# A change to a kernel

A Trainium2 kernel in raw Bass. Each change is traced through the code before it is run; then its result is given, and at the end why.

## The inputs

From the reference program:

~~~python
kernel_name = 'mk_audio_tower_d1_tok_audfeat256_r4_011a84'
~~~

The reference program's inputs, by name, type and shape:

~~~text
x: float32 [8, 375, 64]
L0_tok_l_in_w: float32 [192, 64]
L0_tok_l_in_b: float32 [192]
L0_tok_l_out_w: float32 [64, 64]
L0_tok_l_out_b: float32 [64]
L0_tok_ln1_g: float32 [64]
L0_tok_ln1_b: float32 [64]
L0_tok_ff_w1: float32 [256, 64]
L0_tok_ff_b1: float32 [256]
L0_tok_ff_w2: float32 [64, 256]
L0_tok_ff_b2: float32 [64]
L0_tok_ln2_g: float32 [64]
L0_tok_ln2_b: float32 [64]
L0_tok_m_in_w: float32 [192, 64]
L0_tok_m_in_b: float32 [192]
L0_tok_m_out_w: float32 [64, 64]
L0_tok_m_out_b: float32 [64]
L0_attn_W_Q: float32 [64, 64]
L0_attn_W_K: float32 [64, 64]
L0_attn_W_V: float32 [64, 64]
L0_ffn_Wq_pk: float32 [64, 512]
L0_ffn_pk_keys: float32 [2, 64, 8, 32]
L0_ffn_Wq: float32 [64, 512]
L0_ffn_keys_table: float32 [32768, 64]
L0_ffn_values_table: float32 [32768, 64]
L0_ffn_Wo: float32 [512, 64]
~~~

## The kernel

This version passes the check below. Parts that the changes do not touch are left out, as marked.

~~~python
from contextlib import ExitStack
import concourse.bass as bass
from concourse import mybir
import numpy as np
ALU = mybir.AluOpType
ACT = mybir.ActivationFunctionType
AX = mybir.AxisListType
F32 = mybir.dt.float32
F32R = mybir.dt.float32r
F16 = mybir.dt.float16
BF16 = mybir.dt.bfloat16
B, L, D = 8, 375, 64
NPAIR = B // 2
KSIZE = 32
LOUT = L - KSIZE + 1
NF = L // 2 + 1
S = NF + 1
XCH = 3
XROWS = L // XCH
H = 8
# ... lines 21 to 23 left out
TT = ((0, 128), (128, 128), (256, 88))
NT = len(TT)
DFF = 4 * D
NKEY = 64
TOPK = 16
DKEY = 32
NCH = NKEY * NKEY // 128
NCAND = 100
NEG = -3.0e38
FAR = -30000.0
# ... lines 34 to 48 left out
BIAS = {n: i for i, n in enumerate(("bq1", "bk1", "bv1", "bo1", "g1", "b1", "fb1a", "fb1b", "fb2", "g2", "b2",
                                    "bq2", "bk2", "bv2", "bo2"))}
NBIAS = len(BIAS)
def audio_tower(nc, consts, xrows, xcols, weights, biases, pkw, wq, wo, tables, out):
    with ExitStack() as ctx:
        def sb(name, shape, dt=F32):
            return ctx.enter_context(nc.sbuf_tensor(name, shape, dt))
        ps = ctx.enter_context(nc.psum_tensor("ps", [128, 8, 512], F32))
# ... lines 57 to 59 left out
        def const(name):
            return cst[:, CONST[name][0]:CONST[name][1]]
        def weight(name):
            return wts[:, WT[name][0]:WT[name][1]]
        def bias(name):
# ... lines 65 to 71 stand in the diff
        retention_and_keys(nc, ps, hT, x2T, epst, cst, const, weight, wf, sel, eyeb, causb, wq, wo, tables, out)
def token_mixer(nc, ps, hT, const, weight, bias, epst, cst, wts, bia, consts, xrows, xcols, weights, biases,
                pkw, wf, sel, eyeb, causb):
    with ExitStack() as ctx:
        def sb(name, shape, dt=F32):
            return ctx.enter_context(nc.sbuf_tensor(name, shape, dt))
        def sem(name):
            return ctx.enter_context(nc.semaphore(name))
        pkw_sb = sb("pkw_sb", [DKEY, 2, H, 128])
        s_load, wf_zeroed, wf_mm, wf_ready, cast_done = sem("s_load"), sem("wf_zeroed"), sem("wf_mm"), sem("wf_ready"), sem("cast_done")
        xr = sb("xr", [XROWS, XCH, B * D])
# ... lines 83 to 89 left out
        qz = sb("qz", [128, 2, H, S])
# ... lines 91 to 93 left out
        heads = sb("heads", [128, H])
# ... lines 95 to 135 left out
        two = [slice(0, 2), slice(2, 4)]
        def bank2(b, width=S):
            return ps[:, b, 0:2 * width].rearrange("p (a s) -> p a s", a=2)
        with nc.Block() as block:
# ... lines 140 to 155 left out
            def _(pool):
# ... lines 157 to 167 left out
                def feed_values(p):
                    for kt, (k0, kn) in enumerate(QT):
# ... lines 170 to 174 left out
                def divide_by_sums(p, qt):
# ... lines 176 to 178 left out
                    for g in range(4):
                        hf, at = g % 2, 32 * g
                        a = nc.gpsimd.tensor_tensor(oT[at:at + 32, p, q0:q0 + m], oz[at:at + 32, qt, hf, 0:m], rz[at:at + 32, qt, 0:m], ALU.mult)
# ... lines 182 to 188 left out
                        pool.wait_ge(pv_done, 8 * p + 1)
                        feed_values(p + 1)
                    for qt in range(2):
                        divide_by_sums(p, qt)
# ... lines 193 to 199 stand in the diff
            @block.tensor
            def _(pe):
                def layer_norm(k, x, ready, n_ready, n):
                    for g in range(2):
                        pe.wait_ge(ready, n_ready + g)
                        nc.tensor.matmul(ps[:, g, 0:2 * S], const("mean"), x[:, two[g], :], start=True, stop=True).then_inc(mean_mm, 1)
                    for g in range(2):
                        pe.wait_ge(sqr_done, 2 * k + g + 1)
                        nc.tensor.matmul(ps[:, 2 + g, 0:2 * S], const("mean"), sqr[:, two[g], :], start=True, stop=True).then_inc(var_mm, 1)
# ... lines 209 to 211 left out
                for p in range(NPAIR):
                    for c in range(XCH):
                        mm = nc.tensor.matmul(ps[:, p, 0:2 * NF], xr[:, c, 128 * p:128 * p + 128],
                                              const("dft")[0:XROWS, 2 * NF * c:2 * NF * (c + 1)],
# ... lines 216 to 230 left out
                def scores(k):
# ... lines 232 to 234 left out
                    for hf in range(2):
                        for b2 in range(2):
                            rows = slice(64 * b2, 64 * b2 + 64)
# ... lines 238 to 288 left out
                for g in range(2):
# ... lines 290 to 294 left out
                    nc.tensor.matmul(ps[:, g, 0:2 * S], const("mean"), x1[:, two[g], :], start=True, stop=True).then_inc(mean_mm, 1)
                    if g == 0:
                        keep_busy(5, 3)
                for g in range(2):
                    pe.wait_ge(sqr_done, g + 1)
                    nc.tensor.matmul(ps[:, 2 + g, 0:2 * S], const("mean"), sqr[:, two[g], :], start=True, stop=True).then_inc(var_mm, 1)
# ... lines 301 to 335 left out
                    mm = nc.tensor.transpose(ps[0:kn, 2 + kt, 0:128], s2[:, k0:k0 + kn], const("eye"))
# ... lines 337 to 353 left out
            def _(act):
# ... lines 355 to 390 left out
                def invert_sums(p, qt):
                    m = QT[qt][1]
                    act.wait_ge(oz_ready, 2 * p + (qt + 2))
                    for g in range(4):
                        hf, at, sums = g % 2, 32 * g, 32 * (g + 1 - 2 * (g % 2))
# ... lines 396 to 432 left out
                for k in range(2):
                    act.wait_ge(wf_mm, k + 1)
                    fused = ps[0:64, k, :].rearrange("p (h x) -> p h x", h=H)
                    nc.scalar.activation(wf[0:64, 0, 0:H, k, :], fused, ACT.Copy).then_inc(wf_ready, 1)
                    nc.scalar.activation(wf[64:128, 1, 0:H, k, :], fused, ACT.Copy).then_inc(wf_ready, 1)
            @block.vector
            def _(dve):
                V = nc.vector
                def centre_tokens(k, g):
                    dve.wait_ge(mean_mm, 2 * k + g + 1)
                    V.tensor_tensor(cen[:, two[g], :], x1[:, two[g], :], bank2(g), ALU.subtract).then_inc(cen_done, 1)
                def scale_tokens(k, gain, shift):
                    for g in range(2):
# ... lines 446 to 448 left out
                        V.tensor_scalar(x1[:, two[g], :], sqr[:, two[g], :], shift, None, ALU.add).then_inc(ln_done, 1)
# ... lines 450 to 453 left out
                V.memset(wf[0:64, 0, H, :, :], 0.0).then_inc(wf_zeroed, 1)
                V.memset(wf[0:64, 1, :, :, :], 0.0).then_inc(wf_zeroed, 1)
                V.memset(wf[64:128, 1, H, :, :], 0.0).then_inc(wf_zeroed, 1)
                for p in range(NPAIR):
                    dve.wait_ge(sq_done, p + 1)
                    V.tensor_tensor(amp[:, p, :], sq[:, p, 0:NF], sq[:, p, NF:2 * NF], ALU.add).then_inc(power_done, 1)
# ... lines 460 to 462 left out
                V.tensor_tensor(src[:, :, :], src[:, :, :], const("pe")[:, None, :].to_broadcast([128, NPAIR, S]), ALU.add).then_inc(src_done, 1)
                dve.wait_ge(s_w, 32)
                for g in range(2):
                    dve.wait_ge(qk_mm, 3 + g)
                    V.tensor_scalar(kT[:, two[g], :], bank2(6 + g), bias("bk1"), None, ALU.add).then_inc(k_ready, 1)
                dve.wait_ge(bo_mm, 1)
                V.tensor_scalar(bo[:, :], ps[:, 3, 400:401], bias("bo1"), None, ALU.add).then_inc(bo_ready, 1)
                def row_max(k, t):
                    n = QT[t // 4][1]
                    dve.wait_ge(score_done, k + 1)
                    V.tensor_reduce(negmax[0:n, t % 2, :].rearrange("p (b h) -> p b h", b=2),
                                    ps[0:n, 2 * (t % 2):2 * (t % 2) + 2, 0:2 * S].rearrange("p b (h k) -> p b h k", h=2),
                                    AX.X, ALU.max, negate=True).then_inc(max_done, 1)
                def mask_queries(par, p, hf):
                    q = qT[:, p:p + 1, :]
                    V.tensor_tensor(qz[:, par, 4 * hf:4 * hf + 4, :], q.to_broadcast([128, 4, S]),
                                    heads[:, 4 * hf:4 * hf + 4, None].to_broadcast([128, 4, S]), ALU.mult).then_inc(qz_ready, 1)
# ... lines 480 to 484 left out
                V.tensor_tensor(heads[:, :], const("batch_head")[:, 0:H], const("batch_head")[:, H:2 * H], ALU.add).then_inc(heads_step, 1)
# ... lines 486 to 506 left out
                for g in range(2):
                    dve.wait_ge(proj_mm, g + 1)
                    V.scalar_tensor_tensor(x1[:, two[g], :], bank2(4 + g), bo[:, :], src[:, two[g], :], ALU.add, ALU.add).then_inc(res_done, 1)
# ... lines 510 to 512 left out
                for g in range(2):
                    dve.wait_ge(ff2_mm, 2 * g + 2)
                    V.scalar_tensor_tensor(x1[:, two[g], :], bank2(4 + g), bias("fb2"), x1[:, two[g], :], ALU.add, ALU.add).then_inc(res_done, 1)
# ... lines 516 to 519 left out
                V.tensor_scalar(q2[:, :], ps[:, 6, 0:NPAIR], bias("bq2"), None, ALU.add).then_inc(q2_ready, 1)
                dve.wait_ge(q2_ready, 1)
                dve.wait_ge(zero_done, 3)
                V.tensor_tensor(q2z[:, :, 0:2 * H], q2[:, :, None].to_broadcast([128, NPAIR, 2 * H]),
                                const("batch_head")[:, None, :].to_broadcast([128, NPAIR, 2 * H]), ALU.mult).then_inc(q2z_ready, 1)
                dve.wait_ge(s2_mm, 1)
                V.tensor_reduce(m2[:, 0:1], ps[:, 7, 0:S], AX.X, ALU.max, negate=True).then_inc(soft2, 1)
# ... lines 527 to 536 left out
                V.tensor_tensor(om[:, :, :], ps[:, 5, 0:2 * H * NPAIR].rearrange("p (a h) -> p a h", a=NPAIR),
                                const("batch_head")[:, None, :].to_broadcast([128, NPAIR, 2 * H]), ALU.mult).then_inc(om_done, 1)
                dve.wait_ge(om_done, 1)
                V.tensor_reduce(o2[:, :], om[:, :, :], AX.X, ALU.add).then_inc(o2_ready, 1)
                dve.wait_ge(o2_ready, 1)
                V.tensor_scalar(o2[:, :], o2[:, :], bias("bv2"), None, ALU.add).then_inc(o2_ready, 1)
                dve.wait_ge(tau_mm, 1)
                V.tensor_scalar(sp[:, 0, :], ps[:, 2, 0:NPAIR], bias("bo2"), None, ALU.add).then_inc(plus_done, 1)
# ... lines 545 to 547 left out
                V.scalar_tensor_tensor(sp[:, 2, :], sp[:, 1, :], 2.0, sp[:, 0, :], ALU.mult, ALU.subtract).then_inc(plus_done, 1)
                dve.wait_ge(plus_done, 5)
                V.tensor_tensor(sp[:, 5, :], sp[:, 4, :], sp[:, 1, :], ALU.add).then_inc(plus_done, 1)
# ... lines 551 to 554 left out
                for k in range(5):
# ... lines 556 to 559 left out
                    if k == 0:
                        V.tensor_scalar(tsum[:, 0, :], tau[:, 0, :], 1.0, None, ALU.add).then_inc(tsum_step, 1)
                    else:
                        dve.wait_ge(tsum_step, k)
                        V.scalar_tensor_tensor(tsum[:, k, :], tau[:, k, :], 1.0, tsum[:, k - 1, :], ALU.add, ALU.mult).then_inc(tsum_step, 1)
# ... lines 565 to 568 left out
                    for p in range(NPAIR):
                        V.scalar_tensor_tensor(win[:, k % 2, p, 0:width], frm[:, p, 0:width], tau[:, k, p:p + 1],
                                               frm[:, p, n:n + width], ALU.mult, ALU.add).then_inc(win_step, 1)
# ... lines 572 to 577 left out
def retention_and_keys(nc, ps, hT, x2T, epst, cst, const, weight, wf, sel, eyeb, causb, wq, wo, tables, out):
    with ExitStack() as ctx:
        def sb(name, shape, dt=F32):
            return ctx.enter_context(nc.sbuf_tensor("k_" + name, shape, dt))
# ... lines 582 to 594 stand in the diff
        tab = sb("tab", [128, 2, NCH, 128])
        tab_high = sb("tab_high", [128, 2, 2 * NSPLIT, 128], F32R)
        tab_low = sb("tab_low", [128, 2, 2 * NSPLIT, 128], F32R)
        wqh = sb("wqh", [128, 2, 128])
        wos = sb("wos", [128, H, D])
        y = sb("y", [128, B, NT, D])
        xs = sb("xs", [64, 2, LOUT])
        sS = sb("sS", [128, NT, 2, NKEY])
# ... lines 603 to 606 left out
        fin = sb("fin", [128, NT, TOPK])
        small = sb("small", [128, 5, NT])
        MX, AM, FLOOR, DT, EDT = range(5)
        off = sb("off", [128, NT])
# ... lines 611 to 620 stand in the diff
        gains = sb("gains", [128, LOUT])
        kv = sb("kv", [128, LOUT])
        vw = sb("vw", [128, NT, D])
        qT = sb("qT", [128, 2, LOUT])
# ... lines 625 to 629 left out
        PT = cst[:, CONST["sel"][0]:CONST["sel"][0] + NT * LOUT].rearrange("p (t s) -> p t s", t=NT)
        def pairs_of(t):
            return t.rearrange("p r k s -> p (r k) s")
        cen, sqr, rstd, rcos = [pairs_of(W[:, 2 * k:2 * k + 2, :, :]) for k in range(4)]
        raw = W[:, 0:4, :, :].rearrange("p (w r) k s -> p w (r k) s", w=2)
        spare = tab[:, 1, :, :].rearrange("p c d -> p (c d)")
# ... lines 636 to 638 left out
        dec = [t.rearrange("p (b n) -> p b n", b=2) for t in (spare[:, 2 * NPAIR * LOUT:2 * NPAIR * LOUT + 1296],
                                                              cst[:, CONST["sel"][0]:CONST["sel"][0] + 1296])]
        s_tab, tab_high_ready, tab_low_ready = [sem("s_tab0"), sem("s_tab1")], sem("tab_high_ready"), sem("tab_low_ready")
# ... lines 642 to 653 left out
        a_ready, clamped, low_step, high_ready, x_even, x_odd = (
            sem("a_ready"), sem("clamped"), sem("low_step"), sem("high_ready"), sem("x_even"), sem("x_odd"))
# ... lines 656 to 666 left out
        def wait_alone(eng, s, value):
            eng.wait_ge(s, value)
            eng.sem_inc(passed, 1)
        def split_at(d):
            return SPLITS.index(d)
        def split_before(d, back):
            k = split_at(d) - back
            return SPLITS[k] if k >= 0 else SPLITS[k + NSPLIT] - NDC
        def part_of(t, slot, pair, half):
            if isinstance(pair, int):
# ... lines 677 to 687 stand in the diff
            return ((MID0, NT * 128), (MID0, NT * 128 + 64), (MID1, LOUT))[t]
        def sim_bank(n):
            return 5 if isinstance(n, int) and n == 0 else MID0
        def rounds(eng, body):
            with eng.Fori(0, H // 2) as hh:
                for slot in range(2):
                    body.head(hh, slot)
                    with eng.Fori(0, NPAIR) as pair:
                        for par in range(2):
                            g = hh * 8 + pair + 4 * slot
                            i = hh * 16 + pair * 2 + (8 * slot + par)
                            body.item(i, slot, par, g, pair)
        with nc.Block() as block:
            @block.sync
# ... lines 702 to 712 stand in the diff
                    sync.sem_inc(s, n)
                load(0, 0)
                sync.dma_start(wos[0:64, :, :], wo).then_inc(s_wo, 16)
                sync.wait_ge(ln_done, NPAIR + 2)
                for par in range(2):
                    sync.dma_start(xs[:, par, :], x2T[64 * par:64 * par + 64, 1, :]).then_inc(xs_ready, 16)
                sync.wait_ge(zeroed, 9)
# ... lines 720 to 730 stand in the diff
                    @staticmethod
                    def head(hh, slot):
                        wait_alone(sync, main_done, hh * (16 * NDC) + (8 * NDC * slot + ahead(main_done)))
                        wait_alone(sync, q_mm, hh * 8 + (4 * slot + ahead(q_mm)))
                        load(1 - slot, (hh * 2 + (slot + 1)) % H)
                    @staticmethod
                    def item(i, slot, par, g, pair):
                        turn_scores(i + 1, 1 - par)
                        if par == 1:
                            wait_alone(sync, sim_mm, i + 3)
                            for b in range(2):
                                sync.dma_start(xs[:, b, :], x2T[64 * b:64 * b + 64, bass.ds((pair + 2) % NPAIR, 1), :].rearrange("p a s -> p (a s)")).then_inc(xs_ready, 16)
                        if par == 0:
                            wait_alone(sync, s_mm, i + 1)
                            wait_alone(sync, qs_ready, g + 1)
                            sync.dma_start(qT[64:128, 1, :], qs[:, :]).then_inc(q_second, 16)
                rounds(sync, Body)
# ... lines 748 to 754 stand in the diff
                eye = const("eye")
                for p in range(NPAIR):
                    nc.tensor.matmul(ps[:, p, 0:LOUT], const("mean"), hT[:, p, :], start=True, stop=True).then_inc(mean_mm, 1)
                for p in range(NPAIR):
                    pe.wait_ge(sqr_done, p + 1)
                    nc.tensor.matmul(ps[:, 4 + p, 0:LOUT], const("mean"), sqr[:, p, :], start=True, stop=True).then_inc(var_mm, 1)
                def second_mean(p):
# ... lines 762 to 764 left out
                    nc.tensor.matmul(ps[:, 4, 0:LOUT], const("mean"), hT[:, p, :], start=True, stop=True).then_inc(mean_mm, 1)
                def second_variance(p):
# ... lines 767 to 771 left out
                    nc.tensor.matmul(ps[:, 5, 0:LOUT], const("mean"), sqr[:, p, :], start=True, stop=True).then_inc(var_mm, 1)
# ... lines 773 to 790 left out
                def retention_scores(p):
# ... lines 792 to 795 left out
                    for t, (t0, n) in enumerate(TT):
                        if p > 0 and t < 2:
                            pe.wait_ge(dec_ready, 2 * NT * (p - 1) + (2, 6)[t])
                        for b2 in range(2):
                            rows = slice(64 * b2, 64 * b2 + 64)
# ... lines 801 to 804 left out
                def mix(p):
                    if p >= 2:
                        pe.wait_ge(ret_done, p - 1)
                    for t, (t0, n) in enumerate(TT):
# ... lines 809 to 823 left out
                def first_similarities(n):
                    for t, (t0, m) in enumerate(TT):
                        mm = mm_(ps[0:m, sim_bank(n), 128 * t:128 * t + 128], x2T[:, 0, t0:t0 + m], wf[:, n, 0, :, :], start=True, stop=True)
# ... lines 827 to 854 stand in the diff
                    pe.wait_ge(y_done, i + ahead(y_done))
                    pe.wait_ge(gain_ready, i + ahead(gain_ready))
                    for t, (t0, m) in enumerate(TT):
                        mm = tr_(ps[:, MID1, t0:t0 + m], gain[0:m, pj, t:t + 1].to_broadcast([m, 128]), eye[0:m, 0:m])
                    mm.then_inc(gains_mm, 1)
                def queries(i, slot, pair, pj):
                    wait_alone(pe, kv_ready, i + 1)
                    mm_(ps[:, 4 + pj, 0:LOUT], wqh[:, slot, :], x2T[:, bass.ds(pair, 1), :].rearrange("p a s -> p (a s)"),
                        start=True, stop=True).then_inc(q_mm, 1)
                def project_values(t, head):
                    t0, m = TT[t]
                    bank, c0 = value_area(t)
                    rhs = wos[0:64, head, :] if isinstance(head, int) else wos[0:64, bass.ds(head, 1), :].rearrange("p a d -> p (a d)")
                    return mm_(ps[0:m, bank, c0:c0 + 64], kv[0:64, t0:t0 + m], rhs, start=(bank == MID0), stop=(bank == MID0))
                def causal_mask(t, pj):
                    t0, m = TT[t]
                    bank, c0 = score_area(t, pj)
                    mm_(ps[0:m, bank, c0:c0 + t0 + m], eyeb[0:m, 0:m], causb[0:m, 256 - t0:256 + m], start=(t != 1), stop=False)
                def key_scores(t, pj):
                    t0, m = TT[t]
                    bank, c0 = score_area(t, pj)
                    return mm_(ps[0:m, bank, c0:c0 + t0 + m], qT[64:128, pj, t0:t0 + m], kv[64:128, 0:t0 + m], start=False, stop=(t > 0))
                def similarities(t, par, head):
# ... lines 878 to 880 left out
                def attention_scores(i, pj, pairs, head, following=None):
# ... lines 882 to 895 left out
                    project_values(2, head).then_inc(last_mm, 1)
                    key_scores(1, pj)
                    project_values(0, head)
                    project_values(1, head).then_inc(vw_mm, 1)
# ... lines 900 to 934 left out
                for t, (t0, m) in enumerate(TT):
                    for p in range(NPAIR):
                        mm = tr_(ps[0:m, t, 128 * p:128 * p + 128], hT[:, p, t0:t0 + m], eye)
# ... lines 938 to 946 left out
                pe.wait_ge(y_ready0, NT)
                pe.wait_ge(x_even, 48)
                for d in range(LEAD):
# ... lines 950 to 963 stand in the diff
                        nj = 1 - par
                        for d in range(NDC):
                            pe.wait_ge(w_done, i * NDC + (d + LEAD - 1))
                            if d + LEAD < NDC:
                                log_weights(i, par, d + LEAD)
                            else:
# ... lines 970 to 976 stand in the diff
                                spread_gains(i, nj)
                            if d == 5:
                                if par == 0:
                                    queries(i, slot, pair, nj)
# ... lines 981 to 987 left out
                n = H * B
                spread_gains(n, 1)
                attention_scores(n, 1, H * NPAIR, H - 1)
# ... lines 991 to 993 left out
            def _(act):
# ... lines 995 to 1014 left out
                for t, (t0, n) in enumerate(TT):
                    act.wait_ge(v_mm, t + 1)
                    A(rv[0:n, t, :], ps[0:n, t, :], ACT.Copy).then_inc(v_ready, 1)
                def copy_similarities(n):
                    act.wait_ge(sim_mm, n + 1)
                    if not isinstance(n, int) or n > 0:
                        act.wait_ge(a_ready, n * 2)
                    A(sS[:, 0:2, :, :], ps[:, sim_bank(n), 0:256], ACT.Copy)
                    A(sS[0:88, 2, :, :], ps[0:88, sim_bank(n), 256:384], ACT.Copy).then_inc(sim_ready, 1)
                def candidate_weights(n):
                    act.wait_ge(rel_ready, n + 1)
                    A(ecs[:, :, :], ecs[:, :, :], ACT.Exp)
# ... lines 1027 to 1036 stand in the diff
                    act.wait_ge(log_mm, i * NDC + (d + 1))
                    A(W[:, d % RING, :, :], ps[:, 2 * (d % 2):2 * (d % 2) + 2, 0:LOUT], ACT.Exp).then_inc(e_done, 1)
                def weights_high(i, d):
                    act.wait_ge(main_done, i * NDC + (split_before(d, SPLIT_RING) + 1 + ahead(main_done)))
# ... lines 1041 to 1047 stand in the diff
                    act.wait_ge(gains_mm, i + 1)
                    A(gains[:, :], ps[:, MID1, 0:LOUT], ACT.Copy).then_inc(gains_ready, 1)
                def copy_projected_values(i):
                    act.wait_ge(vw_mm, i + 1)
# ... lines 1052 to 1057 left out
                def probabilities(i, pj, t):
                    act.wait_ge(nmax_done, i * 3 + 3)
                    m, (bank, c0) = TT[t][1], score_area(t, pj)
                    A(P[0:m, t, 0:TT[t][0] + m], ps[0:m, bank, c0:c0 + TT[t][0] + m], ACT.Exp, bias=nmax[0:m, t:t + 1],
# ... lines 1062 to 1066 left out
                for pair in range(NPAIR):
                    for half in range(2):
                        table_high(0, 1, pair, half)
# ... lines 1070 to 1083 left out
                for t, (t0, m) in enumerate(TT):
                    act.wait_ge(y_mm0, t + 1)
                    A(y[0:m, :, t, :], ps[0:m, t, :].rearrange("p (b d) -> p b d", b=B), ACT.Copy).then_inc(y_ready0, 1)
# ... lines 1087 to 1095 left out
                class Body:
                    @staticmethod
                    def head(hh, slot):
# ... lines 1099 to 1131 left out
                n = H * B
# ... lines 1133 to 1138 left out
                for t, (t0, m) in enumerate(TT):
# ... lines 1140 to 1142 left out
            def _(pool):
                G = nc.gpsimd
                G.memset(qT[:, :, :], 0.0).then_inc(zeroed, 1)
                G.memset(sS[:, 2, :, :], 0.0).then_inc(zeroed, 1)
                G.memset(top[:, 2, :, :], 0.0).then_inc(zeroed, 1)
                G.memset(gain[:, :, :], 0.0).then_inc(zeroed, 1)
                G.memset(zz[:, :], 1.0).then_inc(zeroed, 1)
                for w in range(2):
                    for p in range(NPAIR):
                        pool.wait_ge(raw_ready, NPAIR * w + p + 1)
                        if w == 1:
# ... lines 1154 to 1166 stand in the diff
                    for c, lo, hi, k in ((0, 0, 4, 16), (64, 4, 16, 3)):
                        G.tensor_tensor(cand[:, :, c:c + (hi - lo) * k].rearrange("p t (a b) -> p t a b", b=k),
                                        top[:, :, 1, lo:hi, None].to_broadcast([128, NT, hi - lo, k]),
                                        top[:, :, 0, None, 0:k].to_broadcast([128, NT, hi - lo, k]), ALU.add).then_inc(cand_step, 1)
# ... lines 1171 to 1174 left out
                def relative_sums(n):
                    pool.wait_ge(top_step, n * STEPS + 22)
                    G.tensor_tensor(ecs[:, :, :], cand[:, :, :], fin[:, :, 0:1].to_broadcast([128, NT, NCAND]), ALU.subtract).then_inc(rel_ready, 1)
                def floors(n):
                    wait_alone(pool, top_step, n * STEPS + 22)
                    G.tensor_scalar(small[:, AM, :], small[:, AM, :], -DELTA, None, ALU.mult).then_inc(floor_step, 1)
                    G.tensor_scalar(small[:, FLOOR, :], fin[:, :, 0], -80.0, None, ALU.add).then_inc(floor_step, 1)
                def offsets(n):
                    pool.wait_ge(mx_ready, n + 1)
                    G.tensor_tensor(off[:, :], small[:, MX, :], top[:, :, 1, 0], ALU.subtract).then_inc(thr_step, 1)
                    G.tensor_tensor(small[:, DT, :], small[:, MX, :], fin[:, :, 0], ALU.subtract).then_inc(thr_step, 1)
# ... lines 1186 to 1188 left out
                def chosen_weights(n):
                    pool.wait_ge(z_step, n * 2 + 1)
                    pool.wait_ge(ecs_ready, n + 1)
                    G.tensor_tensor(ecs[:, :, :], ecs[:, :, :], rc[:, :, :], ALU.mult).then_inc(z_step, 1)
                def token_gain(n, par):
                    pool.wait_ge(rz_z, n + 1)
                    G.tensor_tensor(gain[:, par, :], small[:, EDT, :], zs[:, :], ALU.mult).then_inc(gain_ready, 1)
                def low_part(n):
                    pool.wait_ge(high_ready, n + 1)
                    G.tensor_tensor(spl[:, :, :, 1, :], aS[:, :, :, :],
                                    spl[:, :, :, 0, :], ALU.subtract).then_inc(low_step, 1)
                def weights_low(i, d):
                    q = split_at(d)
                    pool.wait_ge(high_done, i * NSPLIT + (q + 1))
                    G.tensor_tensor(W_low[:, q % SPLIT_RING, :, :], W[:, d % RING, :, :], W_high[:, q % SPLIT_RING, :, :].bitcast(F32),
                                    ALU.subtract).then_inc(low_done, 1)
                def table_low(slot, head, pair, half):
                    pool.wait_ge(tab_high_ready, head * 8 + (pair * 2 + (half + 1)))
                    G.tensor_tensor(part_of(tab_low, slot, pair, half), rows_of(slot, pair, half),
                                    part_of(tab_high, slot, pair, half).bitcast(F32), ALU.subtract).then_inc(tab_low_ready, 1)
# ... lines 1209 to 1226 left out
                class Body:
                    @staticmethod
                    def head(hh, slot):
# ... lines 1230 to 1259 left out
            def _(dve):
# ... lines 1261 to 1265 left out
                def centred(k, p):
                    dve.wait_ge(mean_mm, NPAIR * k + p + 1)
                    V.tensor_tensor(cen[:, p, :], hT[:, p, :], ps[:, 4 if k else p, 0:LOUT], ALU.subtract).then_inc(cen_done, 1)
# ... lines 1269 to 1275 left out
                for w in range(2):
                    for p in range(NPAIR):
                        dve.wait_ge(rot_mm, NPAIR * w + p + 1)
                        dve.wait_ge(cos_done, NPAIR * w + p + 1)
                        V.tensor_tensor(raw[:, w, p, :], ps[:, 4 * w + p, 0:LOUT], const("sin"), ALU.mult).then_inc(sin_done, 1)
                        dve.wait_ge(sin_done, NPAIR * w + p + 1)
                        V.tensor_tensor(rqk[:, w, p, :], raw[:, w, p, :], rcos[:, p, :], ALU.add).then_inc(rot_ready, 1)
                def decay(p):
                    if p >= 2:
                        dve.wait_ge(ret_mm, p - 1)
                    for t, (t0, n) in enumerate(TT):
                        for b2 in range(2):
                            dve.wait_ge(score_mm, 4 * p + (b2 + 1 if t == 0 else 4))
                            V.tensor_tensor(dec[p % 2][0:n, b2, DCOL[t]:DCOL[t] + LOUT - t0],
                                            ps[0:n, 2 * b2 + SBANK[t], SCOL[t]:SCOL[t] + LOUT - t0],
                                            const("decay")[0:n, 0:LOUT - t0], ALU.mult).then_inc(dec_ready, 1)
                def add(p):
                    dve.wait_ge(ret_mm, p + 1)
                    V.tensor_tensor(hT[:, p, :], hT[:, p, :], ps[:, 6 + p % 2, 0:LOUT], ALU.add).then_inc(ret_done, 1)
# ... lines 1295 to 1303 left out
                def halves_max(n, second):
# ... lines 1305 to 1308 left out
                    for t, (t0, m) in enumerate(TT):
                        for p in range(2):
                            o = top[0:m, t, p, 8:16] if second else top[0:m, t, p, 0:8]
                            V.max(o, (rp if second else sS)[0:m, t, p, :]).then_inc(top_step, 1)
                def halves_drop(n, p):
                    wait_alone(dve, top_step, n * STEPS + 6)
                    for t, (t0, m) in enumerate(TT):
                        V.match_replace(rp[0:m, t, p, :], top[0:m, t, p, 0:8], sS[0:m, t, p, :], NEG).then_inc(top_step, 1)
# ... lines 1317 to 1320 left out
                def sums_max(n, second):
# ... lines 1322 to 1325 left out
                    for t in range(NT):
                        o = fin[:, t, 8:16] if second else fin[:, t, 0:8]
                        V.max(o, (rc if second else cand)[:, t, :]).then_inc(top_step, 1)
                def sums_drop(n):
                    wait_alone(dve, top_step, n * STEPS + 22)
                    for t in range(NT):
                        V.match_replace(rc[:, t, :], fin[:, t, 0:8], cand[:, t, :], NEG).then_inc(top_step, 1)
# ... lines 1333 to 1339 left out
                def softmax_sum(n):
                    dve.wait_ge(z_step, n * 2 + 2)
                    V.tensor_reduce(zs[:, :], ecs[:, :, :], AX.X, ALU.add).then_inc(z_done, 1)
# ... lines 1343 to 1356 left out
                def row_max(i, pj):
                    dve.wait_ge(s_mm, i + 1)
                    for t, (t0, m) in enumerate(TT):
                        bank, c0 = score_area(t, pj)
                        V.tensor_reduce(nmax[0:m, t:t + 1], ps[0:m, bank, c0:c0 + t0 + m], AX.X, ALU.max, negate=True).then_inc(nmax_done, 1)
# ... lines 1362 to 1403 left out
                class Body:
                    @staticmethod
                    def head(hh, slot):
# ... lines 1407 to 1453 left out
def _constants():
# ... lines 1455 to 1484 left out
    sel = np.zeros((128, 2, 8, 128), np.float32)
# ... lines 1486 to 1499 left out
def _arrays(i):
# ... lines 1501 to 1527 left out
    tab = np.concatenate([np.asarray(i["L0_ffn_values_table"]), np.asarray(i["L0_ffn_keys_table"])], 1)
    tab = tab.reshape(H, 2, 8, 4, 2, 32, 128)
# ... lines 1530 to 1543 left out
~~~

## The check

Each version is built for the chip and then run in the instruction-level simulator with its race detector on. The run must end, and the outputs must be finite and agree with the reference within bounds. A version can fail by a data race, a semaphore race, a deadlock, NaN or inf, wrong values, a read of memory that it has not written, or a refusal by the build. The simulator fills memory that was never written with NaN and refuses most reads of bytes that still belong to an earlier tile. The race detector takes semaphore waits and drains, with what follows from them, as order. Queue order serves between TensorE's matmuls and transposes, except in the row-tile case below; on another engine it does not order a compute instruction's write after an earlier compute instruction's read, whatever the distance. It also counts as data races, when nothing orders them, two engines on one PSUM bank and 32-partition quadrant, reads included; two matmuls from different row tiles of one tiling mode into one bank and quadrant; and two Pool instructions in which different Q7 cores both read or both write the same 16 partitions, the cores being counted from each operand's start partition. A wait on an engine's compute instruction covers its earlier compute instructions. Most reads of SBUF or PSUM bytes last written under another tensor's name are refused, padding included.

## Change 1, to the kernel above

~~~diff
--- before.py
+++ after.py
@@ -65,7 +65,7 @@
             return bia[:, BIAS[name]:BIAS[name] + 1]
         wts, bia, epst = sb("wts", [128, NWT]), sb("bia", [128, NBIAS]), sb("epst", [128, 1])
         wf = sb("wf", [128, 2, H + 1, 2, NKEY])
-        sel = sb("sel", [128, 2, 8, 128], F16)
+        sel = sb("sel", [128, 2, 128], F16)
         eyeb = sb("eyeb", [128, 128], BF16)
         causb = sb("causb", [128, 384], BF16)
         token_mixer(nc, ps, hT, const, weight, bias, epst, cst, wts, bia, consts, xrows, xcols, weights, biases, pkw, wf, sel, eyeb, causb)
@@ -193,7 +193,17 @@
                 pool.wait_ge(oT_ready, 2 * NPAIR + 2)
                 pool.wait_ge(s_sel, 16)
                 pool.wait_ge(s_const, 16)
-                nc.gpsimd.tensor_copy(sel[:, :, :, :].rearrange("p w c m -> p (w c m)"), const("sel")).then_inc(cast_done, 1)
+                eye = const("eye")
+                for half in range(2):
+                    r, q = 64 * half, 64 * half + 32
+                    nc.gpsimd.tensor_tensor(sel[r:r + 32, :, :].rearrange("p c (b a) -> p (c b) a", a=16),
+                                            eye[r:r + 32, None, r:r + 16].to_broadcast([32, 16, 16]),
+                                            eye[r:r + 32, None, r + 16:r + 32].to_broadcast([32, 16, 16]), ALU.add).then_inc(cast_done, 1)
+                    pool.wait_ge(cast_done, 2 * half + 1)
+                    nc.gpsimd.tensor_tensor(sel[q:q + 32, :, :].rearrange("p c (b a) -> p (c b) a", a=16),
+                                            eye[q:q + 32, q:q + 16, None].to_broadcast([32, 16, 16]),
+                                            eye[q:q + 32, q + 16:q + 32, None].to_broadcast([32, 16, 16]), ALU.add).then_inc(cast_done, 1)
+                    pool.wait_ge(cast_done, 2 * half + 2)
                 nc.gpsimd.tensor_copy(eyeb[:, :], const("eye")).then_inc(cast_done, 1)
                 nc.gpsimd.memset(causb[:, 0:256], 0.0).then_inc(cast_done, 1)
                 nc.gpsimd.tensor_copy(causb[:, 256:384], const("causal")).then_inc(cast_done, 1)
@@ -582,13 +592,15 @@
         def sem(name):
             return ctx.enter_context(nc.semaphore("k_" + name))
         NDC = NCH // 2
-        WINDOW = (0, 2, 3, 1)
+        WINDOWS = (((0, 0), (1, 1)), ((2, 2), (3, 3)), ((0, 1), (1, 0)), ((2, 3), (3, 2)),
+                   ((2, 0), (3, 1)), ((0, 2), (1, 3)), ((2, 1), (3, 0)), ((0, 3), (1, 2)))
+        NMOVE = 160
+        NLOAD = 16 * 18
         STEPS = 6 + 6 + 6 + 1 + 3 + 3 + 3
         SPLIT = (1, 3)
         SPLITS = [d for d in range(NDC) if d % 4 in SPLIT]
         NSPLIT = len(SPLITS)
         NPART = 2 * NSPLIT // 8
-        FIRST_ROW = (2, 6)
         RING, SPLIT_RING = 8, 4
         LEAD = 5
         MID0, MID1 = 6, 7
@@ -611,10 +623,10 @@
         ecs = sb("ecs", [128, NT, NCAND])
         zs = sb("zs", [128, NT])
         gain = sb("gain", [128, 2, NT])
-        aS = sb("aS", [128, NT, 5, 32])
-        spl = sb("spl", [128, NT, 5, 2, 32], F16)
+        aS = sb("aS", [128, NT, 8, 16])
+        spl = sb("spl", [128, NT, 8, 2, 16], F16)
         XW = 352
-        X = sb("X", [128, 2, 4, XW], F16)
+        X = sb("X", [128, 2, 8, XW], F16)
         W = sb("W", [128, RING, 2, LOUT])
         W_high = sb("W_high", [128, SPLIT_RING, 2, LOUT], F32R)
         W_low = sb("W_low", [128, SPLIT_RING, 2, LOUT], F32R)
@@ -677,11 +689,15 @@
                 at = (2 * pair + half) * NPART
                 return t[:, slot, at:at + NPART, :]
             return t[:, slot, bass.ds(pair * (2 * NPART) + half * NPART, NPART), :]
+        def chunk_of(d, k):
+            i, j = WINDOWS[d // 2][k]
+            return 16 * (i % 2) + 8 * (i // 2) + 4 * (j // 2) + 2 * (j % 2) + d % 2
         def rows_of(slot, pair, half):
-            first = FIRST_ROW[half]
+            odd = tab[:, slot, :, :].rearrange("p (n c) d -> p n c d", c=2)
             if isinstance(pair, int):
-                return tab[:, slot, 8 * pair + first:8 * pair + first + NPART, :]
-            return tab[:, slot, bass.ds(pair * 8 + first, NPART), :]
+                at = (2 * pair + half) * NPART
+                return odd[:, at:at + NPART, 1, :]
+            return odd[:, bass.ds(pair * (2 * NPART) + half * NPART, NPART), 1, :]
         def score_area(t, pj):
             return ((4 + pj, 0), (4 + pj, 128), (MID1, 0))[t]
         def value_area(t):
@@ -702,11 +718,15 @@
             def _(sync):
                 def load(slot, head):
                     if isinstance(head, int):
-                        t, q = tables[head], wq[:, head, :]
+                        t, q = tables[head].rearrange("(v i a) (c u) d -> v i a c u d", v=4, i=2, u=2), wq[:, head, :]
                     else:
-                        t = tables[bass.ds(head, 1)].rearrange("a p c d -> p (a c) d")
+                        t = tables[bass.ds(head, 1)].rearrange("h (v i a) (c u) d -> v i a (h c) u d", v=4, i=2, u=2)
                         q = wq[:, bass.ds(head, 1), :].rearrange("p a d -> p (a d)")
-                    sync.dma_start(tab[:, slot, :, :], t).then_inc(s_tab[slot], 16)
+                    for u in range(2):
+                        for v in range(4):
+                            at = 64 * u + 16 * v
+                            for i2 in range(2):
+                                sync.dma_start(tab[at:at + 16, slot, 16 * i2:16 * i2 + 16, :], t[v, i2, :, :, u, :]).then_inc(s_tab[slot], 16)
                     sync.dma_start(wqh[0:64, slot, 64:128], q).then_inc(s_tab[slot], 16)
                     sync.dma_start(wqh[64:128, slot, 0:64], q).then_inc(s_tab[slot], 16)
                 for s, n in AHEAD.items():
@@ -720,11 +740,21 @@
                 sync.dma_start(qT[64:128, 1, :], qs[:, :]).then_inc(q_second, 16)
                 def turn_scores(n, par):
                     wait_alone(sync, low_step, n + 1)
-                    for odd, done in ((0, x_even), (1, x_odd)):
-                        for t, (t0, m) in enumerate(TT):
-                            rows = -(-m // 16) * 16
-                            sync.dma_start_transpose(X[:, par, odd::2, t0:t0 + rows],
-                                                     spl[0:rows, t, odd:odd + 4, :, :].rearrange("p b x j -> p (b x j)")).then_inc(done, 16)
+                    for t, (t0, m) in enumerate(TT):
+                        rows = -(-m // 16) * 16
+                        sync.dma_start_transpose(X[:, par, 0:2, t0:t0 + rows],
+                                                 spl[0:rows, t, :, :, :].rearrange("p b x j -> p (b x j)")).then_inc(x_even, 16)
+                    wait_alone(sync, x_even, n * 48 + 48)
+                    for half in range(2):
+                        first = X[64 * half:64 * half + 32, par, :, :]
+                        second = X[64 * half + 32:64 * half + 64, par, :, :]
+                        other = X[96 - 64 * half:128 - 64 * half, par, :, :]
+                        sync.dma_start(first[:, 2:4, :], first[:, 0:2, :]).then_inc(x_odd, 16)
+                        for w in range(2):
+                            sync.dma_start(first[:, 4 + w::2, :], first[:, 1 - w:2 - w, :].to_broadcast([32, 2, XW])).then_inc(x_odd, 16)
+                        sync.dma_start(second[:, 4:6, :], second[:, 0:2, :]).then_inc(x_odd, 16)
+                        sync.dma_start(second.rearrange("p (s w) t -> p s w t", w=2)[:, 1::2, :, :],
+                                       other[:, None, 0:2, :].to_broadcast([32, 2, 2, XW])).then_inc(x_odd, 16)
                 turn_scores(0, 0)
                 sync.wait_ge(ret_mm, NPAIR)
                 class Body:
@@ -748,7 +778,7 @@
                 sync.wait_ge(xs_ready, 32 * (H * NPAIR + 1))
                 sync.wait_ge(q_second, 16 * (H * NPAIR + 1))
                 sync.wait_ge(x_even, 48 * (H * B + 1))
-                sync.wait_ge(x_odd, 48 * (H * B + 1))
+                sync.wait_ge(x_odd, NMOVE * (H * B + 1))
             @block.tensor
             def _(pe):
                 mm_, tr_ = nc.tensor.matmul, nc.tensor.transpose
@@ -827,28 +857,27 @@
                     mm.then_inc(sim_mm, 1)
                 def log_weights(i, par, d):
                     for k in range(2):
-                        c = 2 * d + k
-                        mm = mm_(ps[:, 2 * (d % 2) + k, 0:LOUT], sel[:, (c // 8) % 2, c % 8, :], X[:, par, c // 8, 0:LOUT], start=True, stop=True)
+                        rows = slice(64 * k, 64 * k + 64)
+                        mm = mm_(ps[:, 2 * (d % 2) + k, 0:LOUT], sel[rows, d % 2, :], X[rows, par, d // 2, 0:LOUT], start=True, stop=True)
                     mm.then_inc(log_mm, 1)
                 def table_sum(i, slot, par, d):
                     sums = ps[:, 4 + par, 0:LOUT]
                     if d not in SPLITS:
-                        at = 8 * WINDOW[d // 4] + 2 * (d % 4)
                         pe.wait_ge(w_done, i * NDC + (d + 1))
                         for k in range(2):
-                            mm = mm_(sums, tab[:, slot, at + k, :], W[:, d % RING, k, :], start=(d == 0 and k == 0),
+                            mm = mm_(sums, tab[:, slot, chunk_of(d, k), :], W[:, d % RING, k, :], start=(d == 0 and k == 0),
                                      stop=(d == NDC - 1 and k == 1))
                     else:
                         q = split_at(d)
-                        at = 2 * (WINDOW[d // 4] * len(SPLIT) + SPLIT.index(d % 4))
+                        at = [chunk_of(d, k) // 2 for k in range(2)]
                         pe.wait_ge(high_done, i * NSPLIT + (q + 1))
                         for k in range(2):
                             for t in (tab_high, tab_low):
-                                mm_(sums, t[:, slot, at + k, :], W_high[:, q % SPLIT_RING, k, :],
+                                mm_(sums, t[:, slot, at[k], :], W_high[:, q % SPLIT_RING, k, :],
                                     start=(d == 0 and k == 0 and t is tab_high), stop=False)
                         pe.wait_ge(low_done, i * NSPLIT + (q + 1))
                         for k in range(2):
-                            mm = mm_(sums, tab_high[:, slot, at + k, :], W_low[:, q % SPLIT_RING, k, :], start=False,
+                            mm = mm_(sums, tab_high[:, slot, at[k], :], W_low[:, q % SPLIT_RING, k, :], start=False,
                                      stop=(d == NDC - 1 and k == 1))
                     mm.then_inc(main_done, 1)
                 def spread_gains(i, pj):
@@ -950,14 +979,14 @@
                     if d >= 2:
                         pe.wait_ge(w_done, d - 1)
                     if d == 4:
-                        pe.wait_ge(x_odd, 48)
+                        pe.wait_ge(x_odd, NMOVE)
                     log_weights(0, 0, d)
                 pe.wait_ge(bank_zeroed, 1)
                 pe.wait_ge(s_wo, 16)
                 class Body:
                     @staticmethod
                     def head(hh, slot):
-                        wait_alone(pe, s_tab[slot], hh * 48 + 48)
+                        wait_alone(pe, s_tab[slot], hh * NLOAD + NLOAD)
                         wait_alone(pe, tab_low_ready, hh * 16 + (8 * slot + 8))
                     @staticmethod
                     def item(i, slot, par, g, pair):
@@ -970,7 +999,7 @@
                                 if d + LEAD == NDC:
                                     pe.wait_ge(x_even, i * 48 + 96)
                                 if d + LEAD - NDC == NDC // 4:
-                                    pe.wait_ge(x_odd, i * 48 + 96)
+                                    pe.wait_ge(x_odd, i * NMOVE + 2 * NMOVE)
                                 log_weights(i + 1, nj, d + LEAD - NDC)
                             table_sum(i, slot, par, d)
                             if d == 1:
@@ -1027,10 +1056,9 @@
                     act.wait_ge(thr_step, n * 2 + 2)
                     A(small[:, EDT, :], small[:, DT, :], ACT.Exp).then_inc(ecs_ready, 1)
                 def high_part(n):
-                    act.wait_ge(clamped, n * 2 + 2)
+                    act.wait_ge(clamped, n + 1)
                     if not isinstance(n, int):
                         act.wait_ge(x_even, n * 48)
-                        act.wait_ge(x_odd, n * 48)
                     A(spl[:, :, :, 0, :], aS[:, :, :, :], ACT.Copy).then_inc(high_ready, 1)
                 def exponentials(i, d):
                     act.wait_ge(main_done, i * NDC + (d - RING + 1 + ahead(main_done)))
@@ -1041,7 +1069,7 @@
                     act.wait_ge(w_done, i * NDC + (d + 1))
                     A(W_high[:, split_at(d) % SPLIT_RING, :, :], W[:, d % RING, :, :], ACT.Copy).then_inc(high_done, 1)
                 def table_high(slot, loads, pair, half):
-                    act.wait_ge(s_tab[slot], loads * 48)
+                    act.wait_ge(s_tab[slot], loads * NLOAD)
                     o, rows = part_of(tab_high, slot, pair, half), rows_of(slot, pair, half)
                     A(o, rows, ACT.Copy).then_inc(tab_high_ready, 1)
                 def copy_gains(i):
@@ -1154,13 +1182,11 @@
                             pool.wait_ge(rot_ready, p + 1)
                         nc.gpsimd.tensor_tensor(rcos[:, p, :], raw[:, w, p, :], const("cos"), ALU.mult).then_inc(cos_done, 1)
                 def centre(n, a, o):
-                    G.tensor_tensor(aS[:, :, a:4:2, :], sS[:, :, a, :].rearrange("p t (u j) -> p t u j", u=2),
-                                    o.to_broadcast([128, NT, 2, 32]), ALU.subtract).then_inc(a_ready, 1)
+                    G.tensor_tensor(aS[:, :, a::2, :], sS[:, :, a, :].rearrange("p t (u j) -> p t u j", u=4),
+                                    o.to_broadcast([128, NT, 4, 16]), ALU.subtract).then_inc(a_ready, 1)
                 def clamp_scores(n):
                     wait_alone(pool, a_ready, n * 2 + 2)
-                    G.tensor_scalar(aS[:, :, 4, :], aS[:, :, 0, :], -NEG, FAR, ALU.min, ALU.max).then_inc(clamped, 1)
-                    wait_alone(pool, clamped, n * 2 + 1)
-                    G.tensor_scalar(aS[:, :, 0:4, :], aS[:, :, 0:4, :], -NEG, FAR, ALU.min, ALU.max).then_inc(clamped, 1)
+                    G.tensor_scalar(aS[:, :, :, :], aS[:, :, :, :], -NEG, FAR, ALU.min, ALU.max).then_inc(clamped, 1)
                 def candidates(n):
                     pool.wait_ge(top_step, n * STEPS + 18)
                     pool.wait_ge(z_done, n)
~~~

### Trace

1. The hunks in order.
- `sel` shrinks to [128, 2, 128] F16.
- Pool builds `sel` from `eye` in four `tensor_tensor` ops, each followed by a wait on `cast_done`.
- `WINDOWS`, `NMOVE` = 160 and `NLOAD` = 288 appear; `WINDOW` and `FIRST_ROW` go.
- `aS`, `spl` and `X` become 8 blocks of 16, 8 pairs of 16, and 8 slots.
- `chunk_of` is new, and `rows_of` picks odd chunks.
- `load` uses 16 table DMAs.
- `turn_scores` does three transposes, a wait on `x_even`, then ten copies on `x_odd`.
- `log_weights` uses 64-row operands; `table_sum` uses `chunk_of`.
- Counts change for `s_tab`, `x_odd` and `clamped`; `high_part` loses its `x_odd` wait.
- `centre` and `clamp_scores` follow the new `aS`.

2. `sel`. Rows r..r+31 get `eye[r+j, r+a] + eye[r+j, r+16+a]`, which is 1 where j mod 16 = a. Rows q..q+31 get 1 where j mod 16 = 8c + b. All 128 rows and both c are written, so no NaN remains. Is there a clash of Pool cores, since a start at partition 32 puts cores 0 and 1 on 32–63? Waits for 1, 2, 3 and 4 follow the four ops, before the full-width `tensor_copy(eyeb...)` reads `eye`. `pool.wait_ge(s_const, 16)` precedes the first. Closed. No printed line elsewhere waits on `cast_done`.

3. Layout of the scores. `aS[:, :, a::2, :]` puts half a, quarter u, in block 2u + a. `spl` flattens to 8·2·16 = 256, two transpose blocks, the same shape as before. Slot 0 holds, by 32 partitions, (a0 u0), (a1 u0), (a0 u1), (a1 u1); slot 1 holds quarters 2 and 3. That is windows (0,0),(1,1) and (2,2),(3,3).

4. The copies. For half 0, `first[:, 2:4]` takes i = 0, 2; slots 4 and 6 take i = 2; slots 5 and 7 take i = 0. Half 1 gives 1, 3; 3; 1. `second[:, 4:6]` gives j = 0, 2 and 1, 3. The rearranged destination `[:, 1::2]` is slots 2, 3, 6, 7, and `other` (96:128, or 32:64 for half 1) gives j = 1, 3, 1, 3 and 0, 2, 0, 2. Every entry of `WINDOWS` matches, for example slot 7: (0,3),(1,2). Five DMAs per half, ten in all, make 160. Destinations are disjoint and sources are slots 0:2 only. `wait_alone(sync, x_even, n * 48 + 48)` precedes them, which is what the Trainium skill's DMA page asks: a DMA reading an earlier one's bytes must wait on the completion semaphore. The 352 columns are all transposed (128 + 128 + 96).

5. Table chunks. The old slots meant (a0, a1) = (0,0),(1,0),(1,1),(0,1), and `WINDOW` (0,2,3,1) makes the old chunk 16·w0 + 8·w1 + c8. The new split c = 2·c16 + u gives c16 = 8·w0 + 4·w1 + c8//2, and p = 32v + 16·i2 + a lands on 64u + 16v + a = 16(4u + v) + a. That agrees with output row 16b + a, b = 4u + v. `chunk_of` = 16(i%2) + 8(i//2) + 4(j//2) + 2(j%2) + d%2 agrees for every window, provided half 0 is the 32-lane index of the table. The host transpose and old `sel` contents are left out; the reshape `(H, 2, 8, 4, 2, 32, 128)` is consistent with it.

6. Split chunks. Odd d means an odd chunk 2n + 1, and `rows_of` copies that chunk into part slot n; `table_sum` uses chunk // 2 = n. `NPART` = 2, eight pieces, 16 slots. The first trip (0, 0) covers n = 0, 1; the last (3, 1) covers 14, 15. Closed.

7. Loads. 2·4·2 = 16 plus two for `wqh` is 18, times 16 is 288. PE waits 288 at hh = 0 and 1152 at hh = 3; ACT waits `loads * NLOAD`. Partitions 0..127 and chunks 0..31 are covered. The dynamic view merges h of size 1, as the old `(a c)` did with an equally unmergeable stride.

8. `log_weights`. K is 64 at partition 0 for k = 0 and at 64 for k = 1: two row tiles. Do they meet in one bank? Banks are 2(d%2) + k, so k = 0 writes only 0 and 2, and k = 1 only 1 and 3. Earlier full-height writes to banks 0–2 were drained before `pe.wait_ge(y_ready0, NT)`. `log_mm` on k = 1 covers k = 0, since the Trainium skill's TensorE page says matmuls complete in program order. ACT's reads of the reused bank are covered by `w_done`: at d, exponentials through d + 3 are done.

9. `clamped` falls to one per item and `high_part` waits n + 1: consistent. The in-place clamp covers all of `aS`. `spl` is now read only by transposes, so `x_even` alone guards its rewrite.

10. Does dropping `act.wait_ge(x_odd, n * 48)` let turn n+1 raise `x_odd` before turn n has finished? PE waits for turn n's total at d = 15 of item n-1 (d + 5 - 16 = 4), before `log_weights(n, 4)`. Turn n+1 is issued by sync in item n after `low_step` n+2, which follows `high_part(n+1)` on ACT. If ACT issues that after `exponentials(n, 4)`, which waits `log_mm` 16n + 5, the order holds. The ACT and Pool bodies are left out, so the position cannot be read. `high_part(n+1)` needs the candidate chain of item n+1 and must come after `log_weights(n-1, 15)`, which suggests a place well inside item n. The question stays open, leaning to ordered.

11. Reuse of `X`. Turn n+2 rewrites slots that `log_weights(n, 15)` read. The old transposes wrote all slots behind the same `low_step` wait, and the last read is still at d = 15. The copies of turn n are finished before `log_weights(n, 4)` by PE's `x_odd` wait, hence before that. PE reads slots 0 and 1 for d < 4 after `x_even` and slot 2 first at d = 4 after `x_odd`. Closed.

12. Space. `X` +5632 B, `sel` -3584, `aS` -384, `spl` -384: +1280 B net in the second phase. Growth is small and the total cannot be formed.

13. Deadlock: sync's new wait depends only on transposes it has already issued, so no cycle forms.

14. Forecast. Values, counts, banks and first writes agree. The riskiest access is the `x_odd` increment of consecutive turns, ordered through `log_mm` and ACT's unseen order; if that fails it shows as a semaphore race. A pass is the likelier outcome, with PE's `pe.wait_ge(x_odd, i * NMOVE + 2 * NMOVE)` guarding the copied slots.

Verdict before the run: it passes the check (chance of passing: 66 in 100).

### Result

The version passed the check. It also gave the right result on a Trainium2 chip.

## Why change 1 passed

A near version failed with a data race:

~~~text
RaceCondition: Serialization hazard (Pool instruction with Q7 core 0 reading SBUF partitions 32-47 then Pool instruction with Q7 core 2 reading SBUF partitions 32-47): the earlier instruction is Pool instruction #65 and engine Pool is only synchronized with Pool instructions through #63 when the current instruction issues; two Q7 cores both reading, or both writing, the same 16 SBUF partitions at the same time can corrupt data and hang the Pool engine (seen on trn2 hardware). Make the Pool engine wait for the earlier instruction's completion before it issues the current one.
Earlier instruction:
[cut]
~~~

From that version to this one:

~~~diff
--- before.py
+++ after.py
@@ -200,7 +200,9 @@
                                             eye[r:r + 32, None, r:r + 16].to_broadcast([32, 16, 16]),
                                             eye[r:r + 32, None, r + 16:r + 32].to_broadcast([32, 16, 16]), ALU.add).then_inc(cast_done, 1)
+                    pool.wait_ge(cast_done, 2 * half + 1)
                     nc.gpsimd.tensor_tensor(sel[q:q + 32, :, :].rearrange("p c (b a) -> p (c b) a", a=16),
                                             eye[q:q + 32, q:q + 16, None].to_broadcast([32, 16, 16]),
                                             eye[q:q + 32, q + 16:q + 32, None].to_broadcast([32, 16, 16]), ALU.add).then_inc(cast_done, 1)
+                    pool.wait_ge(cast_done, 2 * half + 2)
                 nc.gpsimd.tensor_copy(eyeb[:, :], const("eye")).then_inc(cast_done, 1)
                 nc.gpsimd.memset(causb[:, 0:256], 0.0).then_inc(cast_done, 1)
~~~

The place most likely to break is the new Pool code that builds `sel`. By the message's rule, two Q7 cores must not both read the same 16 partitions unless Pool waits in between. Cores are counted from the operand's start partition.

The op on rows `q:q + 32` with `half` 0 starts at partition 32, so core 0 reads partitions 32-47 of `eye`. The later `nc.gpsimd.tensor_copy(eyeb[:, :], const("eye"))` starts at 0, so there core 2 reads 32-47. That is the message's pair of cores and partitions, so these two instructions fit #65 and the message's later instruction, with the two `half` 1 ops between them. The four `sel` ops alone cover disjoint rows.

In the passing version `pool.wait_ge(cast_done, 2 * half + 2)` reaches 4 at `half` 1, before the copy. A wait on an engine's compute instruction covers its earlier compute instructions, so all four ops have finished. The near version lacked both waits, and Pool was synchronized only through #63. By this count the wait for 4 suffices for this pair; a version with that wait alone is not run.

The value remapping also holds: the three transposes and ten copies per turn give every entry of `WINDOWS`, and `chunk_of` matches the loaded table.

The trace in hindsight. The forecast was right. Step 2 decided it: it named the clash of Q7 cores and the waits for 1 to 4 before the full-width copy.

Step 9 is false in "`spl` is now read only by transposes": `low_part` on Pool also reads `spl[:, :, :, 0, :]`. The finding survives, since each turn's transposes wait on `low_step`, so `x_even` comes after that read.

Step 10 rested on left-out ACT and Pool bodies; its "must come after `log_weights(n-1, 15)`" is a guess. The pass shows that the detector found `x_odd` ordered in that run. Step 5's host layout and step 8's `w_done` source were also unprinted.

The recounts agree: 288 and 1152 for `s_tab`, 160 for `x_odd`, +1280 B of space.

To carry over. When Pool work on a 32-partition slice is followed by a full-width Pool op that reads or writes the same partitions, in whatever tensor, count the Q7 cores from each operand's start partition and look for a Pool wait on completion between them.
